# Two transformer layers: rotary attention, experts, block attention, channel mix

A Trainium2 kernel in raw Bass, and a series of changes to it. Each change is traced through the code, then its result is given.

The kernel keeps the residual `core.x` in SBUF and runs four sublayers over it, each after a `normalize`; `channel_mix` stores the result to `out`. Every stage is built from blocks in which each engine has its own instruction stream, and semaphores order the streams. The main loop of `block_attention` makes 8 iterations (2 batches by 4 head groups) of 32 slots; a unit is one head of one 128-row query tile, and 8 units form a group. In a slot the PE scores the next unit, transposes the previous unit's probabilities into `tr_ps`, and issues value matmuls of an earlier group from `probs_T` into `out_ps`, while the scalar engine exponentiates and copies, and the vector engine takes row maxima, forms `attn_T` and adds to the residual. The first slots work on a group that does not exist, so `probs_T[1]`, `v_cur`, `den` and `rden_b` are cleared beforehand under `cleared` and `junk_cleared`.

## The inputs

The reference program's inputs, by name, type and shape:

~~~text
L0_attn_x: float32 [2, 1024, 128]
L0_attn_ln_gamma: float32 [128]
L0_attn_ln_beta: float32 [128]
L0_attn_w_qkv: float32 [128, 3072]
L0_attn_w_out: float32 [1024, 128]
L0_ffn_switch_w: float32 [128, 8]
L0_ffn_switch_b: float32 [8]
L0_ffn_w1: float32 [8, 128, 512]
L0_ffn_b1: float32 [8, 512]
L0_ffn_w2: float32 [8, 512, 128]
L0_ffn_b2: float32 [8, 128]
L1_attn_Wq: float32 [128, 128]
L1_attn_bq: float32 [128]
L1_attn_Wk: float32 [128, 128]
L1_attn_bk: float32 [128]
L1_attn_Wv: float32 [128, 128]
L1_attn_bv: float32 [128]
L1_attn_Wo: float32 [128, 128]
L1_attn_bo: float32 [128]
L1_ffn_W_r: float32 [128, 128]
L1_ffn_W_k: float32 [128, 128]
L1_ffn_W_v: float32 [128, 128]
L1_ffn_mu_r: float32 [128]
L1_ffn_mu_k: float32 [128]
~~~

## The kernel

This version passes the check below. Parts that the changes do not touch are left out, as marked.

~~~python
from contextlib import ExitStack
import numpy as np
import concourse.bass as bass
from concourse import mybir
P = 128
B, N, D = 2, 1024, 128
T = B * N // P
TB = N // P
H0, DH0 = 16, 64
PAIRS = B * H0 // 2
HP = H0 // 2
SLOTS = 2 * TB
E, F = 8, 512
FC = F // P
H1, DH1, WIN = 16, 8, 32
HG = 4
EPS = 1e-5
ALU = mybir.AluOpType
ACT = mybir.ActivationFunctionType
AX = mybir.AxisListType
F32 = mybir.dt.float32
F32R = mybir.dt.float32r
def spread(ap, shape):
    return ap.rearrange("p (n o) -> p n o", o=1).broadcast_to(shape)
class Core:
    def __init__(self, nc, stack):
        self.nc, self.stack = nc, stack
        self.x = self.sb("residual", [P, T, D], F32)
        self.xT = self.sb("normed_T", [P, B * N], F32)
        self.ident = self.sb("ident", [P, P], F32)
    def sb(self, name, shape, dt):
        return self.stack.enter_context(self.nc.sbuf_tensor(name, shape, dt))
    def sem(self, name):
        return self.stack.enter_context(self.nc.semaphore(name))
def normalize(nc, core, tag, first_load=None, affine=None):
    LOADS = 4
    rounds = 2 if affine else 1
    with ExitStack() as st:
        sb = lambda n, s: st.enter_context(nc.sbuf_tensor(f"{tag}_{n}", s, F32))
# ... lines 40 to 44 left out
        tp = [st.enter_context(nc.psum_tensor(f"{tag}_tp{i}", [P, 512], F32)) for i in range(4)]
# ... lines 46 to 54 left out
        TL = T // LOADS
        with nc.Block() as block:
            if first_load is not None:
                @block.sync
                def _(sp):
                    rows = first_load.rearrange("b (t p) d -> p (b t) d", p=P)
                    for i in range(LOADS):
                        sp.dma_start(core.x[:, i * TL:(i + 1) * TL, :], rows[:, i * TL:(i + 1) * TL, :]).then_inc(x_loaded[i], 16)
                    for i, v in enumerate(affine):
                        sp.dma_start(gb[:, i:i + 1], v.rearrange("(d o) -> d o", o=1)).then_inc(affine_loaded, 16)
                @block.gpsimd
                def _(pool):
                    nc.gpsimd.memset(core.ident[:], 0.0).then_inc(ident_ready, 1)
                    pool.wait_ge(ident_ready, 1)
                    nc.gpsimd.affine_select(out=core.ident[:], in_=core.ident[:], compare_op=ALU.not_equal, fill=1.0,
                                            base=0, pattern=[[-1, P]], channel_multiplier=1).then_inc(ident_ready, 1)
# ... lines 71 to 101 left out
            def _(pe):
                if first_load is not None:
                    pe.wait_ge(ident_ready, 2)
                for t in range(T):
                    if t % 4 == 0:
                        pe.wait_ge(xn_ready, t // 4 + 1)
                    ins = nc.tensor.transpose(tp[t // 4][:, t % 4 * P:(t % 4 + 1) * P], xn[:, t, :], core.ident[:])
                    if t % 4 == 3:
                        ins.then_inc(xnT_ready, 1)
            @block.scalar
            def _(act):
                for k in range(rounds):
                    act.wait_ge(var_ready, k + 1)
                    nc.scalar.activation(root[:], var[:], ACT.Sqrt).then_inc(root_ready, 1)
                if affine:
                    act.wait_ge(affine_loaded, 32)
                for i in range(T // 4):
                    act.wait_ge(xnT_ready, i + 1)
                    dst = core.xT[:, i * 512:(i + 1) * 512]
                    if affine:
                        nc.scalar.activation(dst, tp[i][:], ACT.Identity, bias=gb[:, 1:2], scale=gb[:, 0:1]).then_inc(copied, 1)
                    else:
                        nc.scalar.activation(dst, tp[i][:], ACT.Copy).then_inc(copied, 1)
def rotary_attention(nc, core, rope, w_qkv, w_out):
    with ExitStack() as st:
        sb = lambda n, s, dt=F32: st.enter_context(nc.sbuf_tensor(f"a0_{n}", s, dt))
        ps = lambda n, s: st.enter_context(nc.psum_tensor(f"a0_{n}", s, F32))
# ... lines 129 to 161 left out
        STACKED = [64, 128]
# ... lines 163 to 167 left out
        ITEM_SLOTS = [0, 1, 2, 3, 4, 5, 6, 7, 8, 9, 10, 11, 14, 15]
        ITEMS, FIRST_ITEMS = len(ITEM_SLOTS), 6
        ITEM = {s: FIRST_ITEMS + i for i, s in enumerate(ITEM_SLOTS)}
        LAST_ITEM = {2: FIRST_ITEMS, 3: FIRST_ITEMS + 1, 7: FIRST_ITEMS + 2}
        PAIRS2 = PAIRS // 2
        def unit(s):
            return 2 * (s // 4) + s % 4 // 2, s % 2
        def progress(it, par):
            return lambda m, c: it * (2 * m) + (par * m + c)
        LAST = lambda m, c: m * PAIRS + c
        BEFORE = lambda m, c: -m + c
        with nc.Block() as block:
            @block.sync
            def _(sp):
# ... lines 182 to 202 left out
                sp.dma_start(tables[:], rope.rearrange("t p n -> p t n")).then_inc(tables_loaded, 16)
                sp.wait_ge(misc_free, 2)
                swap_halves(0)
                sp.wait_ge(misc_free, 4)
                swap_halves(1)
                sp.wait_ge(misc_ready, FIRST_ITEMS)
# ... lines 209 to 213 left out
                with sp.Fori(0, PAIRS2) as it:
                    for par in range(2):
# ... lines 216 to 219 left out
                        for i, slot in ((0, 1), (1, 5)):
                            sp.wait_ge(misc_free, at(ITEMS, ITEM[slot] + 1))
                            sp.wait_ge(summed[i], at(1, 1))
                            swap_halves(i)
                        sp.wait_ge(lo_ready[0], at(1, 2))
                        stack_q(1 - par)
                        sp.wait_ge(misc_ready, at(ITEMS, ITEM[7] + 1))
                        sp.dma_start(wo_cur[:], w_out[bass.ds(wo_row, P), :]).then_inc(wo_loaded, 16)
                        sp.wait_ge(misc_ready, at(ITEMS, ITEM[9] + 1))
                        load_operands(next_col, next_row)
                        sp.wait_ge(lo_ready[1], at(1, 2))
# ... lines 231 to 267 left out
            def _(pe):
# ... lines 269 to 284 left out
                def transposes(s):
                    for k in range(TB):
                        last = nc.tensor.transpose(tr_ps[k // 4][:, k % 4 * P:k % 4 * P + P],
                                                   probs[s % 4][:, k * P:k * P + P], core.ident[:])
                        if k % 4 == 3:
                            last.then_inc(tr_ready[k // 4], 1)
                def slot(s, par, at, item, last=False):
                    if not last or s == 0:
# ... lines 293 to 300 left out
                    if not last or s == 0:
                        for i in range(2):
                            pe.wait_ge(tr_copied[i], at(SLOTS, s))
                        transposes(s - 1)
                    if s in item:
                        pe.wait_ge(misc_free, at(ITEMS, item[s]))
                        if s in (0, 1, 4, 5):
                            if s == 0:
# ... lines 309 to 318 left out
                        else:
                            pe.wait_ge(attn_ready, at(4, s // 4 + 1))
                            pe.wait_ge(wo_loaded, at(16, 16 if s > 7 else 0))
                            for q in range(2):
                                ins = nc.tensor.matmul(misc_ps[:, q * P:q * P + P], attn_T[:, q * P:q * P + P], wo_cur[:],
                                                       start=True, stop=True)
                            ins.then_inc(misc_ready, 1)
                    if not last or s < 5:
                        r, grp = (s - 5) % 4, (s - 5) // 4 % 2
                        if r == 0:
                            for i in range(2):
                                pe.wait_ge(tr_copied[i], at(SLOTS, s))
                            pe.wait_ge(attn_ready, at(4, s // 4 + 1))
                            if s == 5:
                                pe.wait_ge(misc_free, at(ITEMS, 0))
                        for k in (2 * r, 2 * r + 1):
                            for h in range(2):
# ... lines 336 to 341 left out
                for k in range(FIRST_ITEMS):
                    if k:
                        pe.wait_ge(misc_free, k)
                    if k < 4:
                        project_T(k // 2, k % 2)
# ... lines 347 to 363 left out
            def _(act):
                def copy_item(dst, width=512):
                    nc.scalar.activation(dst, misc_ps[:, 0:width], ACT.Copy).then_inc(misc_free, 1)
                def copy_tr(s, i):
                    tile, h = unit((s - 1) % SLOTS)
                    nc.scalar.activation(probs_T[(s - 1) // 4 % 2][:, h, 4 * i:4 * i + 4, tile % 2 * P:tile % 2 * P + P],
                                         tr_ps[i][:].rearrange("p (k q) -> p k q", k=4), ACT.Copy).then_inc(tr_copied[i], 1)
                def slot(s, par, at, item, last=False):
                    if not last:
# ... lines 373 to 375 left out
                    if not last or s == 0:
                        for i in range(2):
                            act.wait_ge(tr_ready[i], at(SLOTS, s + 1))
                            copy_tr(s, i)
                    if s in item and s % 4 != 3:
                        act.wait_ge(misc_ready, at(ITEMS, item[s] + 1))
                        if s in (0, 1, 4, 5):
                            i = s // 4
# ... lines 384 to 402 left out
            def _(dve):
# ... lines 404 to 411 left out
                def slot(s, par, at, batch, item, last=False):
# ... lines 413 to 419 left out
                    if s % 4 == 1:
                        dve.wait_ge(pv_done, at(4, s // 4 + 1))
                        dve.wait_ge(misc_free, at(ITEMS, item[s - 3] + 1 if s > 1 else FIRST_ITEMS - 1))
                        nc.vector.tensor_tensor(attn_T[:], out_ps[:, 0:256], rden_b[:], ALU.mult).then_inc(attn_ready, 1)
                    if s % 4 == 3:
                        dve.wait_ge(misc_ready, at(ITEMS, item[s] + 1))
                        rows = core.x[:, bass.ds(batch[s > 7] * TB + 2 * ((s // 4 + 2) % 4), 2), :]
                        nc.vector.tensor_tensor(rows, misc_ps[:, 0:256].rearrange("p (t d) -> p t d", t=2), rows, ALU.add)\
                            .then_inc(misc_free, 1)
                    if not last:
                        if s in (3, 7):
# ... lines 431 to 456 left out
def experts(nc, core, sw, sb_, w1, b1, w2, b2):
    with ExitStack() as st:
        sb = lambda n, s, dt=F32: st.enter_context(nc.sbuf_tensor(f"f0_{n}", s, dt))
        ps = lambda n, s: st.enter_context(nc.psum_tensor(f"f0_{n}", s, F32))
        sem = lambda n: core.sem(f"f0_{n}")
        TG = B * N // 512
# ... lines 463 to 486 left out
        with nc.Block() as block:
            @block.sync
            def _(sp):
                def load_expert(e, par):
                    sp.dma_start(w1_cur[par][:], w1.rearrange("e d f -> d e f")[:, bass.ds(e, 1), :].rearrange("d e f -> d (e f)"))\
                        .then_inc(weights_loaded, 16)
                    sp.dma_start(w2_cur[par][:], w2.rearrange("e (c p) d -> p (e c) d", p=P)[:, bass.ds(e * FC, FC), :])\
                        .then_inc(weights_loaded, 16)
                sp.dma_start(switch[:], sw).then_inc(small_loaded, 16)
                sp.dma_start(switch_b[:], sb_.rearrange("(o e) -> o e", o=1).broadcast_to([P, E])).then_inc(small_loaded, 16)
                sp.dma_start(b1_rows[:], b1.rearrange("e (c p) -> (e c) p", p=P)).then_inc(small_loaded, 16)
                sp.dma_start(b2_rows[:], b2).then_inc(small_loaded, 16)
                load_expert(0, 0)
                load_expert(1, 1)
                with sp.Fori(0, E // 2) as it:
                    for par in range(2):
                        e = sp.snap((it * 2 + par + 2) % E)
                        sp.wait_ge(y_ready, it * (2 * TG) + (par + 1) * TG)
                        load_expert(e, par)
                sp.wait_ge(weights_loaded, 32 * (E + 2))
            @block.gpsimd
            def _(pool):
                nc.gpsimd.iota(iota[:], pattern=[[1, E]], base=-E, channel_multiplier=0, allow_small_or_imprecise_dtypes=True).then_inc(iota_ready, 1)
# ... lines 510 to 557 left out
            def _(act):
# ... lines 559 to 561 left out
                def keep_b1(e, par):
                    nc.scalar.activation(b1_cur[par][:], b1_T[:, bass.ds(e * FC, FC)], ACT.Copy).then_inc(b1_kept, 1)
                act.wait_ge(b1_ready, 1)
                nc.scalar.activation(b1_T[:], bias_ps[:, 0:E * FC], ACT.Copy).then_inc(b1_copied, 1)
                act.wait_ge(shifted_ready, 1)
                nc.scalar.activation(expd[:], shifted[:], ACT.Exp).then_inc(expd_ready, 1)
                for i in range(T // 4):
                    act.wait_ge(gt_ready, i + 1)
                    nc.scalar.activation(gates_T[:, i * 512:i * 512 + 512], bias_ps[0:E, :], ACT.Copy).then_inc(gt_copied, 1)
                act.wait_ge(b1_copied, 1)
                keep_b1(0, 0)
# ... lines 573 to 626 left out
def block_attention(nc, core, consts, Wq, bq, Wk, bk, Wv, bv, Wo, bo):
    G = H1 // HG
    ITERS = B * G
    GR = TB // 2
    UNITS = GR * 2 * HG
    FIX = UNITS - 2 * HG
    VT = TB + GR - 1
    with ExitStack() as st:
        sb = lambda n, s, dt=F32: st.enter_context(nc.sbuf_tensor(f"a1_{n}", s, dt))
# ... lines 636 to 641 left out
        with ExitStack() as st2:
            sb2 = lambda n, s, dt=F32: st2.enter_context(nc.sbuf_tensor(f"a1p_{n}", s, dt))
            ps2 = lambda n, s: st2.enter_context(nc.psum_tensor(f"a1p_{n}_ps", s, F32))
# ... lines 645 to 664 left out
            STEPS = 2 * G * 4
            with nc.Block() as block:
                @block.sync
                def _(sp):
                    for i, m in enumerate((Wq, Wk, Wv, Wo)):
                        sp.dma_start(w[:, i, :], m).then_inc(loaded, 16)
                    row = lambda v: v.rearrange("(o d) -> o d", o=1)
                    sp.dma_start(b_row[:, 0, :], row(bq)).then_inc(loaded, 16)
                    sp.dma_start(b_row[:, 1, :], row(bk)).then_inc(loaded, 16)
                    sp.dma_start(bv_b[:], row(bv).broadcast_to([P, D])).then_inc(loaded, 16)
                    sp.dma_start(bo_b[:], row(bo).broadcast_to([P, D])).then_inc(loaded, 16)
                    sp.dma_start(part[:], consts["part"]).then_inc(loaded, 16)
                    sp.dma_start(block_mask[:], consts["block_mask"]).then_inc(loaded, 16)
                    sp.wait_ge(wT_copied, 1)
                    sp.wait_ge(zeroed, 1)
                    for h in range(H1):
                        sp.dma_start(wo_g[32 * (h % HG):32 * (h % HG) + DH1, h // HG, :], w_T[h * DH1:h * DH1 + DH1, 3, :])\
                            .then_inc(wo_placed, 16)
                    sp.wait_ge(wo_placed, 16 * H1)
                @block.gpsimd
                def _(pool):
                    nc.gpsimd.memset(ones[:], 1.0)
                    nc.gpsimd.memset(wo_g[:], 0.0).then_inc(zeroed, 1)
                    pool.wait_ge(v_added, 4)
                    for b in range(B):
                        pairs = v_all[:, b, 0:TB, :].rearrange("p (g o) d -> p g o d", o=2)
                        ins = nc.gpsimd.tensor_tensor(pair_sum[:, b], pairs[:, :, 0, :], pairs[:, :, 1, :], ALU.add)
                    ins.then_inc(pair_ready, 1)
                    pool.wait_ge(pair_ready, 1)
                    nc.gpsimd.tensor_copy(v_all[:, :, TB + GR - 2, :], pair_sum[:, :, GR - 1, :]).then_inc(sums_ready, 1)
                    for g in reversed(range(GR - 2)):
                        pool.wait_ge(sums_ready, GR - 2 - g)
                        nc.gpsimd.tensor_tensor(v_all[:, :, TB + g, :], v_all[:, :, TB + g + 1, :], pair_sum[:, :, g + 1, :], ALU.add)\
                            .then_inc(sums_ready, 1)
                @block.tensor
                def _(pe):
                    pe.wait_ge(loaded, 160)
                    for i in range(4):
                        ins = nc.tensor.transpose(w_ps[:, i * D:i * D + D], w[:, i, :], core.ident[:])
                    ins.then_inc(wT_ready, 1)
                    pe.wait_ge(rep_ready, 2)
                    pe.wait_ge(zeroed, 1)
                    for i in range(2 * G):
                        ins = nc.tensor.matmul(b_ps[:, 2 * i:2 * i + 1], b_rep[:, i // G, i % G * HG:(i % G + 1) * HG].rearrange("o h r d -> o (h r d)"),
                                               ones[0:1, 0:1], start=True, stop=True)
                    ins.then_inc(b_ready, 1)
                    for k in range(STEPS):
                        i, g, c = k // (4 * G), k // 4 % G, k % 4
                        if k >= 2:
                            pe.wait_ge(full_ready, k - 1)
                        nc.tensor.matmul(s_ps[k % 2][:], w_rep[:, i, g * HG:(g + 1) * HG].rearrange("p h r d -> p (h r d)"),
                                         core.xT[:, c * 512:c * 512 + 512], start=True, stop=True).then_inc(proj_ready, 1)
                        if k % 8 == 7:
                            q = k // 8
                            if q >= 2:
                                pe.wait_ge(v_added, q - 1)
                            for t in range(4 * q, 4 * q + 4):
                                ins = nc.tensor.matmul(v_ps[q % 2][:, t % 4 * D:t % 4 * D + D], core.xT[:, t * P:t * P + P], w_T[:, 2, :],
                                                       start=True, stop=True)
                            ins.then_inc(v_ready, 1)
                @block.scalar
                def _(act):
                    act.wait_ge(wT_ready, 1)
                    nc.scalar.activation(w_T[:].rearrange("p i d -> p (i d)"), w_ps[:], ACT.Copy).then_inc(wT_copied, 1)
                    act.wait_ge(b_copied, 1)
                    for k in range(STEPS):
                        i, g = k // (4 * G), k // 4 % G
                        act.wait_ge(proj_ready, k + 1)
                        if k >= 2:
                            act.wait_ge(stack_ready, k - 1)
                        nc.scalar.activation(full[k % 2][:], s_ps[k % 2][:], ACT.Identity, bias=b_col[:, k // 4:k // 4 + 1],
                                             scale=float(DH1) ** -0.5 if i == 0 else 1.0).then_inc(full_ready, 1)
                @block.vector
                def _(dve):
# ... lines 739 to 776 left out
        ps = lambda n, s: st.enter_context(nc.psum_tensor(f"a1_{n}", s, F32))
# ... lines 778 to 783 left out
        scores_ready, masked, negmax_ready, probs_ready, later_kept = (sem(n) for n in ("scores_ready", "masked", "negmax_ready", "probs_ready", "later_kept"))
        tr_ready = [sem("tr_lo_ready"), sem("tr_hi_ready")]
        tr_copied = [sem("tr_lo_copied"), sem("tr_hi_copied")]
        pv_done, attn_ready, rden_ready, rden_col_ready, den_whole = (sem(n) for n in ("pv_done", "attn_ready", "rden_ready", "rden_col_ready", "den_whole"))
        misc_ready, misc_free = sem("misc_ready"), sem("misc_free")
        ITEMS = 2 * GR
        ITEM = {2 * HG * g + q: 2 * g + q - 3 for g in range(GR) for q in (3, 4)}
        LAST_ITEM = {3: 0, 4: 1, 2 * HG + 4: 2}
        UG = 2 * HG
        Q_LOADS = 16 * HG
        ITERS2 = ITERS // 2
        def unit(s):
            s %= UNITS
            return s // UG, s // HG % 2 + 2 * (s // UG), s % HG
        def tiles(grp):
            return 2 * grp + 2 + (grp < GR - 1)
        def hi_copies(s):
            return 1 + max(0, s - UG)
        def act_copies_hi(grp, h):
            return grp == GR - 1 and h % 2 == 1
        def progress(it, par):
            return lambda m, c: it * (2 * m) + (par * m + c)
        LAST = lambda m, c: m * ITERS + c
        with nc.Block() as block:
            @block.sync
            def _(sp):
                flat_q, flat_k = (src[:].bitcast(F32).rearrange("p g n -> p (g n)") for src in (q_all, k_all))
                def load_q(col, grp):
                    for h in reversed(range(HG)):
                        rows = slice(32 * h, 32 * h + 32)
                        sp.dma_start(q_cur[grp % 2][rows, h, :].bitcast(F32), flat_q[rows, bass.ds(col, N)][:, 2 * P * grp:2 * P * (grp + 1)])\
                            .then_inc(q_loaded[grp % 2], 16)
                def load_k(col, par):
                    sp.dma_start(k_cur[par][:].bitcast(F32), flat_k[:, bass.ds(col, N)]).then_inc(k_loaded[par], 16)
                load_k(0, 0)
                sp.wait_ge(q_cleared, 1)
                load_q(0, 0)
                load_q(0, 1)
                with sp.Fori(0, ITERS2) as it:
                    for par in range(2):
                        n = it * 2 + par
                        col = sp.snap(n % G * (B * N) + n // G * N)
                        next_col = sp.snap((n + 1) % G * (B * N) + (n + 1) // G % B * N)
                        for grp in range(GR):
                            sp.wait_ge(scores_ready, it * (2 * UNITS) + (par * UNITS + UG * (grp + 1)))
                            if grp == 0:
                                load_k(next_col, 1 - par)
                            load_q(col if grp < GR - 2 else next_col, (grp + 2) % GR)
                for i in range(2):
                    sp.wait_ge(q_loaded[i], Q_LOADS * (ITERS * GR // 2 + 1))
                    sp.wait_ge(k_loaded[i], 16 * (ITERS2 + 1 - i))
            @block.gpsimd
            def _(pool):
                nc.gpsimd.memset(q_cur[0][:].bitcast(F32), 0.0)
                nc.gpsimd.memset(q_cur[1][:].bitcast(F32), 0.0).then_inc(q_cleared, 1)
                nc.gpsimd.memset(v_cur[0][:], 0.0)
                nc.gpsimd.memset(v_cur[1][:], 0.0)
                nc.gpsimd.memset(zeros[:].bitcast(F32), 0.0)
                for grp in range(GR - 1):
                    nc.gpsimd.memset(more_keys[:, grp:grp + 1], float(N - 2 * P * (grp + 1) - 1))
                nc.gpsimd.memset(probs_T[1][:, 0:3], 0.0)
                nc.gpsimd.memset(ones[:], 1.0).then_inc(cleared, 1)
                pool.wait_ge(cleared, 1)
                def copy_v(g, b, par):
                    flat = v_all[:].rearrange("p b t d -> p (b t) d")
                    src = flat[:, bass.ds(b * VT, VT), bass.ds(g * HG * DH1, HG * DH1)].rearrange("p t (h d) -> p t h d", h=HG)
                    nc.gpsimd.tensor_copy(v_cur[par][:, :, :, 0:DH1], src).then_inc(v_copied, 1)
                def spread_rden(at, grp):
                    pool.wait_ge(rden_col_ready, at(GR, grp + 1))
                    nc.gpsimd.tensor_tensor(rden[:], spread(rden_col[:], [P, UG, 32]), ones[:], ALU.mult).then_inc(rden_ready, 1)
                copy_v(0, 0, 0)
                with pool.Fori(0, ITERS2) as it:
                    for par in range(2):
                        at = progress(it, par)
                        n = it * 2 + par + 1
                        next_g, next_b = pool.snap(n % G), pool.snap(n // G % B)
                        for s in range(FIX):
                            grp = unit(s)[0]
                            keys = 2 * P * (grp + 1)
# ... lines 863 to 872 left out
            def _(pe):
# ... lines 874 to 884 left out
                def slot(s, par, at, item, last=False):
                    if not last or s == 0:
                        pe.wait_ge(probs_ready, at(UNITS, s))
                    if not last:
                        if s == UNITS - 1:
                            pe.wait_ge(k_loaded[1 - par], it * 16 + 16 * (par + 1))
                            pe.wait_ge(q_loaded[0], at(Q_LOADS * GR // 2, Q_LOADS * (GR // 2 + 1)))
                            scores(0, 1 - par)
                        else:
                            if (s + 1) % UG == 0:
                                grp = (s + 1) // UG
                                pe.wait_ge(q_loaded[grp % 2], at(Q_LOADS * GR // 2, Q_LOADS * (grp // 2 + 1)))
                            scores(s + 1, par)
                    if not last or s == 0:
                        grp, tile, h = unit(s - 1)
                        n = tiles(grp)
                        pe.wait_ge(tr_copied[0], at(UNITS, s))
                        if n > 4:
                            pe.wait_ge(tr_copied[1], at(FIX, hi_copies(s - 1) if s else 0))
                        for k in range(n):
                            src = probs[(s - 1) % 4][:, k * P:k * P + P] if k < 2 * grp + 2 else \
                                probs[(s - 1) % 4][:, k * P:k * P + 1].broadcast_to([P, P])
                            ins = nc.tensor.transpose(tr_ps[k // 4][:, k % 4 * P:k % 4 * P + P], src, core.ident[:])
                            if k == 3 or (k == n - 1 and n < 4):
                                ins.then_inc(tr_ready[0], 1)
                            elif k == n - 1:
                                ins.then_inc(tr_ready[1], 1)
                    if s in item:
                        pe.wait_ge(misc_free, at(ITEMS, item[s]))
                        for q in range(2):
                            cols = slice(q * P, q * P + P)
                            if s % UG == 3:
                                if q == 0:
                                    pe.wait_ge(rden_ready, at(GR, s // UG + 1))
                                ins = nc.tensor.transpose(misc_ps[:, cols], rden[:, q * HG:(q + 1) * HG, :].rearrange("p h d -> p (h d)"), core.ident[:])
                            else:
                                if q == 0:
                                    pe.wait_ge(attn_ready, at(GR, s // UG + 1))
                                ins = nc.tensor.matmul(misc_ps[:, cols], attn_T[:, cols], wo_g[:].rearrange("p g d -> p (g d)")[:, wo_cols(s)], start=True, stop=True)
                        ins.then_inc(misc_ready, 1)
                    if not last or s < UG + 1:
                        grp, r = (s - UG - 1) // UG % GR, (s - 1) % UG
                        if r == 0:
                            pe.wait_ge(tr_copied[0], at(UNITS, s))
                            if tiles(grp) > 4:
                                pe.wait_ge(tr_copied[1], at(FIX, hi_copies(s - 1)))
                            pe.wait_ge(attn_ready, at(GR, s // UG + 1))
                            if s == UG + 1:
                                pe.wait_ge(v_copied, at(1, 1))
                        n = tiles(grp)
                        done = [r] if n < UG else [0, 1] if r == 0 else [r + 1]
                        for k in [k for k in done if k < n]:
                            for h in range(HG):
                                tile = k if k < 2 * grp + 2 else TB + grp
                                ins = nc.tensor.matmul(out_ps[32 * h:32 * h + 32, 0:256], v_cur[par if s > UG else 1 - par][:, tile, h, :],
                                                       probs_T[grp % 2][:, k, h, :], start=k == 0, stop=k == n - 1)
                            if k == n - 1:
                                ins.then_inc(pv_done, 1)
                pe.wait_ge(cleared, 1)
                pe.wait_ge(junk_cleared, 1)
                for h in range(HG):
                    ins = nc.tensor.matmul(out_ps[32 * h:32 * h + 32, 0:256], v_cur[1][:, 0, h, :], probs_T[1][:, 0, h, :], start=True, stop=True)
                ins.then_inc(pv_done, 1)
                pe.wait_ge(k_loaded[0], 16)
                pe.wait_ge(q_loaded[0], Q_LOADS)
                scores(0, 0)
                with pe.Fori(0, ITERS2) as it:
                    for par in range(2):
                        n = it * 2 + par
                        wo_cols = lambda s, n=n: bass.ds((n % G if s > 2 * UG else (n + G - 1) % G) * D, D)
                        for s in range(UNITS):
                            slot(s, par, progress(it, par), ITEM)
# ... lines 957 to 960 left out
            def _(act):
                def slot(s, at, item, last=False):
                    if not last:
                        grp, tile, h = unit(s)
                        keys = 2 * P * (grp + 1)
                        n = keys + (keys < N)
                        act.wait_ge(negmax_ready, at(UNITS, s + 1))
                        act.wait_ge(later_kept, at(FIX, min(max(s - 3, 0), FIX)))
                        nc.scalar.activation(probs[s % 4][:, 0:n], score_ps[s % 2][:, 0:n], ACT.Exp, bias=negmax[:, s:s + 1],
                                             accum_out=den[:, s:s + 1]).then_inc(probs_ready, 1)
                    if not last or s == 0:
                        grp, tile, h = unit(s - 1)
                        n = min(4, tiles(grp))
                        act.wait_ge(tr_ready[0], at(UNITS, s + 1))
                        nc.scalar.activation(probs_T[grp % 2][:, 0:n, h, tile % 2 * P:tile % 2 * P + P],
                                             tr_ps[0][:, 0:n * P].rearrange("p (k q) -> p k q", k=n), ACT.Copy).then_inc(tr_copied[0], 1)
                        n = tiles(grp) - 4
                        if act_copies_hi(grp, h):
                            act.wait_ge(tr_ready[1], at(FIX, hi_copies(s - 1) + 1 if s else 1))
                            nc.scalar.activation(probs_T[grp % 2][:, 4:4 + n, h, tile % 2 * P:tile % 2 * P + P],
                                                 tr_ps[1][:, 0:n * P].rearrange("p (k q) -> p k q", k=n), ACT.Copy).then_inc(tr_copied[1], 1)
                    if s in item and s % UG == 3:
                        act.wait_ge(misc_ready, at(ITEMS, item[s] + 1))
                        nc.scalar.activation(rden_b[:], misc_ps[:, 0:256], ACT.Copy).then_inc(misc_free, 1)
                act.wait_ge(junk_cleared, 1)
                with act.Fori(0, ITERS2) as it:
                    for par in range(2):
                        for s in range(UNITS):
                            slot(s, progress(it, par), ITEM)
                for s in range(2 * UG):
                    slot(s, LAST, LAST_ITEM, last=True)
            @block.vector
            def _(dve):
                def row_max(s, at):
                    grp, tile, h = unit(s)
                    keys = 2 * P * (grp + 1)
                    n = keys + (keys < N)
# ... lines 998 to 1002 left out
                def slot(s, at, batch, item, last=False):
                    if not last:
                        dve.wait_ge(scores_ready, at(UNITS, s + 2))
                        row_max(s + 1, at)
                    if s % UG == 1 and (not last or s == 1):
                        dve.wait_ge(probs_ready, at(UNITS, s if not last else 0))
                        dve.wait_ge(later_kept, at(FIX, s - 1))
                        c = (s - UG - 1) % UNITS
                        if c < FIX:
                            nc.vector.tensor_tensor(den[:, c:c + UG], den[:, c:c + UG], later[:, c:c + UG], ALU.add).then_inc(den_whole, 1)
                            dve.wait_ge(den_whole, at(GR - 1, c // UG + 1))
                        nc.vector.reciprocal(rden_col[:], den[:, c:c + UG]).then_inc(rden_col_ready, 1)
                    if s % UG == 0:
                        dve.wait_ge(pv_done, at(GR, s // UG + 1))
                        dve.wait_ge(misc_free, at(ITEMS, 2 * (s // UG) - 1 if s > 0 or last else 0))
                        nc.vector.tensor_tensor(attn_T[:], out_ps[:, 0:256], rden_b[:], ALU.mult).then_inc(attn_ready, 1)
                    if not last or s == 0:
                        grp, tile, h = unit(s - 1)
                        n = tiles(grp) - 4
                        if n > 0 and not act_copies_hi(grp, h):
                            dve.wait_ge(tr_ready[1], at(FIX, hi_copies(s - 1) + 1 if s else 1))
                            nc.vector.tensor_copy(probs_T[grp % 2][:, 4:4 + n, h, tile % 2 * P:tile % 2 * P + P],
                                                  tr_ps[1][:, 0:n * P].rearrange("p (k q) -> p k q", k=n)).then_inc(tr_copied[1], 1)
                    if s in item and s % UG == 4:
                        dve.wait_ge(misc_ready, at(ITEMS, item[s] + 1))
                        rows = core.x[:, bass.ds(batch[s > 2 * UG] * TB + 2 * ((s // UG + 2) % GR), 2), :]
                        nc.vector.tensor_tensor(rows, misc_ps[:, 0:256].rearrange("p (t d) -> p t d", t=2), rows, ALU.add).then_inc(misc_free, 1)
                nc.vector.memset(probs[3][:], 0.0)
                nc.vector.memset(probs_T[1][:, 3:], 0.0)
                nc.vector.memset(den[:], 1.0)
                nc.vector.memset(rden_b[:], 0.0).then_inc(junk_cleared, 1)
                dve.wait_ge(junk_cleared, 1)
                dve.wait_ge(cleared, 1)
                dve.wait_ge(scores_ready, 1)
                row_max(0, lambda m, c: c)
                with dve.Fori(0, ITERS2) as it:
                    for par in range(2):
                        n = it * 2 + par
                        batch = ((n + ITERS - 1) // G % B, n // G % B)
                        for s in range(UNITS):
                            slot(s, progress(it, par), batch, ITEM)
                for s in range(2 * UG):
                    slot(s, LAST, (B - 1, 0), LAST_ITEM, last=True)
def channel_mix(nc, core, W_r, W_k, W_v, mu_r, mu_k, out):
    with ExitStack() as st:
        sb = lambda n, s: st.enter_context(nc.sbuf_tensor(f"f1_{n}", s, F32))
        ps = lambda n: st.enter_context(nc.psum_tensor(f"f1_{n}", [P, 512], F32))
        sem = lambda n: core.sem(f"f1_{n}")
        G = B * N // 512
# ... lines 1052 to 1066 left out
        with nc.Block() as block:
            @block.sync
            def _(sp):
                for i, m in enumerate((W_r, W_k, W_v)):
                    sp.dma_start(w_rows[:, i, :], m).then_inc(loaded, 16)
                for i, m in enumerate((mu_r, mu_k)):
                    sp.dma_start(mu[:, i:i + 1], m.rearrange("(d o) -> d o", o=1)).then_inc(loaded, 16)
                rows = out.rearrange("b (t p) d -> p (b t) d", p=P)
                for g in range(G):
                    sp.wait_ge(x_done, g + 1)
                    sp.dma_start(rows[:, 4 * g:4 * g + 4, :], core.x[:, 4 * g:4 * g + 4, :]).then_inc(stored, 16)
                sp.wait_ge(stored, 16 * G)
            @block.tensor
            def _(pe):
# ... lines 1081 to 1106 left out
            def _(act):
                act.wait_ge(wT_ready, 1)
                nc.scalar.activation(w[:].rearrange("p i d -> p (i d)"), w_ps[:, 0:3 * D], ACT.Copy).then_inc(wT_copied, 1)
                for g in range(G):
                    act.wait_ge(k_ready, g + 1)
                    if g >= 2:
                        act.wait_ge(sq_done, g - 1)
                    nc.scalar.activation(k_relu[g % 2][:], k_ps[g % 2][:], ACT.Relu).then_inc(relu_done, 1)
                    act.wait_ge(r_ready, g + 1)
                    if g >= 2:
                        act.wait_ge(prod_done, g - 1)
                    nc.scalar.activation(gate[g % 2][:], r_ps[g % 2][:], ACT.Sigmoid).then_inc(gate_done, 1)
            @block.vector
            def _(dve):
                dve.wait_ge(loaded, 80)
                nc.vector.tensor_scalar(rest[:], mu[:], -1.0, 1.0, ALU.mult, ALU.add).then_inc(rest_ready, 1)
                dve.wait_ge(rest_ready, 1)
                xT = core.xT[:].rearrange("p (b n) -> p b n", b=B)
                for i in (1, 0):
                    nc.vector.tensor_scalar(mixed[i][:], xT, mu[:, i:i + 1], None, ALU.mult).then_inc(scaled, 1)
                for i in (1, 0):
                    dve.wait_ge(scaled, 2 - i)
                    nc.vector.scalar_tensor_tensor(out=mixed[i][:, :, 1:N], in0=xT[:, :, 0:N - 1], scalar=rest[:, i:i + 1],
                                                   in1=mixed[i][:, :, 1:N], op0=ALU.mult, op1=ALU.add).then_inc(mixed_ready, 1)
                for g in range(G + 1):
                    if g < G:
                        dve.wait_ge(relu_done, g + 1)
                        if g >= 2:
                            dve.wait_ge(v_ready, g - 1)
                        nc.vector.tensor_tensor(k_sq[g % 2][:], k_relu[g % 2][:], k_relu[g % 2][:], ALU.mult).then_inc(sq_done, 1)
                    if g:
                        dve.wait_ge(v_ready, g)
                        dve.wait_ge(gate_done, g)
                        p = prod[(g - 1) % 2]
                        nc.vector.tensor_tensor(p[:], v_ps[(g - 1) % 2][:], gate[(g - 1) % 2][:], ALU.mult).then_inc(prod_done, 1)
                        dve.wait_ge(prod_done, g)
                        rows = core.x[:, 4 * (g - 1):4 * g, :]
                        nc.vector.tensor_tensor(rows, rows, p[:].rearrange("p (t d) -> p t d", t=4), ALU.add).then_inc(x_done, 1)
def build(nc, a, c, out):
    with ExitStack() as stack:
        core = Core(nc, stack)
        normalize(nc, core, "n0", first_load=a["L0_attn_x"], affine=(a["L0_attn_ln_gamma"], a["L0_attn_ln_beta"]))
        rotary_attention(nc, core, c["rope"], a["L0_attn_w_qkv"], a["L0_attn_w_out"])
        normalize(nc, core, "n1")
        experts(nc, core, *(a[f"L0_ffn_{n}"] for n in ("switch_w", "switch_b", "w1", "b1", "w2", "b2")))
        normalize(nc, core, "n2")
        block_attention(nc, core, c, *(a[f"L1_attn_{n}"] for n in ("Wq", "bq", "Wk", "bk", "Wv", "bv", "Wo", "bo")))
        normalize(nc, core, "n3")
        channel_mix(nc, core, *(a[f"L1_ffn_{n}"] for n in ("W_r", "W_k", "W_v", "mu_r", "mu_k")), out)
def rope_tables():
    inv = (1.0 / np.float32(10000.0) ** (np.arange(0, DH0, 2, dtype=np.float32) / np.float32(DH0))).astype(np.float32)
    pos = np.maximum(np.arange(N) - 1, 0).astype(np.float32)
    ang = (pos[None, :] * inv[:, None]).astype(np.float32)
    cos, sin = np.tile(np.cos(ang), (4, 1)), np.tile(np.concatenate([-np.sin(ang), np.sin(ang)]), (2, 1))
    s = np.float32(DH0 ** -0.5)
    return np.stack([cos * s, sin * s, cos, sin]).astype(np.float32)
def part_signs():
    low = np.tile(np.repeat(np.array([[0, 0, 1, 1], [0, 1, 0, 1]]), DH1, axis=1), (1, HG))
    return np.stack([1 - 2 * low[0], low[0], 1 - 2 * low[1], low[1]], axis=1).astype(np.float32)
def block_mask():
    blk = np.arange(P) // WIN
    return (blk[:, None] >= blk[None, :]).astype(np.float32)
_INS = ['L0_attn_x', 'L0_attn_ln_gamma', 'L0_attn_ln_beta', 'L0_attn_w_qkv', 'L0_attn_w_out', 'L0_ffn_switch_w', 'L0_ffn_switch_b',
        'L0_ffn_w1', 'L0_ffn_b1', 'L0_ffn_w2', 'L0_ffn_b2', 'L1_attn_Wq', 'L1_attn_bq', 'L1_attn_Wk', 'L1_attn_bk', 'L1_attn_Wv',
        'L1_attn_bv', 'L1_attn_Wo', 'L1_attn_bo', 'L1_ffn_W_r', 'L1_ffn_W_k', 'L1_ffn_W_v', 'L1_ffn_mu_r', 'L1_ffn_mu_k']
def kernel(**inputs):
# ... lines 1173 to 1176 left out
    for name in _INS:
        arrays[f"in_{name}"] = np.ascontiguousarray(inputs[name])
        a[name] = nc.dram_tensor(f"in_{name}", arrays[f"in_{name}"].shape, F32, kind="ExternalInput").ap()
    for name, value in (("rope", rope_tables()), ("part", part_signs()), ("block_mask", block_mask())):
        arrays[f"const_{name}"] = value
        c[name] = nc.dram_tensor(f"const_{name}", value.shape, F32, kind="ExternalInput").ap()
    out = nc.dram_tensor("out", (B, N, D), F32, kind="ExternalOutput").ap()
# ... lines 1184 to 1186 left out
~~~

## The check

Each version is built for the chip and then run in the instruction-level simulator with its race detector on. The run must end, and the outputs must be finite and agree with the reference within bounds. A version can fail by a data race (a PSUM bank conflict among them), a semaphore race, a deadlock, NaN or inf, wrong values, a read of memory that it has not written, or a refusal by the build. The simulator fills memory that was never written with NaN and refuses most reads of bytes that still belong to an earlier tile.

## Change 1, to the kernel above

~~~diff
--- before.py
+++ after.py
@@ -15,6 +15,7 @@
 H1, DH1, WIN = 16, 8, 32
 HG = 4
 EPS = 1e-5
+STAGE = "all"
 ALU = mybir.AluOpType
 ACT = mybir.ActivationFunctionType
 AX = mybir.AxisListType
@@ -799,8 +800,6 @@
             return 2 * grp + 2 + (grp < GR - 1)
         def hi_copies(s):
             return 1 + max(0, s - UG)
-        def act_copies_hi(grp, h):
-            return grp == GR - 1 and h % 2 == 1
         def progress(it, par):
             return lambda m, c: it * (2 * m) + (par * m + c)
         LAST = lambda m, c: m * ITERS + c
@@ -841,7 +840,6 @@
                 nc.gpsimd.memset(zeros[:].bitcast(F32), 0.0)
                 for grp in range(GR - 1):
                     nc.gpsimd.memset(more_keys[:, grp:grp + 1], float(N - 2 * P * (grp + 1) - 1))
-                nc.gpsimd.memset(probs_T[1][:, 0:3], 0.0)
                 nc.gpsimd.memset(ones[:], 1.0).then_inc(cleared, 1)
                 pool.wait_ge(cleared, 1)
                 def copy_v(g, b, par):
@@ -931,14 +929,12 @@
                             pe.wait_ge(attn_ready, at(GR, s // UG + 1))
                             if s == UG + 1:
                                 pe.wait_ge(v_copied, at(1, 1))
-                        n = tiles(grp)
-                        done = [r] if n < UG else [0, 1] if r == 0 else [r + 1]
-                        for k in [k for k in done if k < n]:
+                        if r < tiles(grp):
                             for h in range(HG):
-                                tile = k if k < 2 * grp + 2 else TB + grp
+                                tile = r if r < 2 * grp + 2 else TB + grp
                                 ins = nc.tensor.matmul(out_ps[32 * h:32 * h + 32, 0:256], v_cur[par if s > UG else 1 - par][:, tile, h, :],
-                                                       probs_T[grp % 2][:, k, h, :], start=k == 0, stop=k == n - 1)
-                            if k == n - 1:
+                                                       probs_T[grp % 2][:, r, h, :], start=r == 0, stop=r == tiles(grp) - 1)
+                            if r == tiles(grp) - 1:
                                 ins.then_inc(pv_done, 1)
                 pe.wait_ge(cleared, 1)
                 pe.wait_ge(junk_cleared, 1)
@@ -974,11 +970,6 @@
                         act.wait_ge(tr_ready[0], at(UNITS, s + 1))
                         nc.scalar.activation(probs_T[grp % 2][:, 0:n, h, tile % 2 * P:tile % 2 * P + P],
                                              tr_ps[0][:, 0:n * P].rearrange("p (k q) -> p k q", k=n), ACT.Copy).then_inc(tr_copied[0], 1)
-                        n = tiles(grp) - 4
-                        if act_copies_hi(grp, h):
-                            act.wait_ge(tr_ready[1], at(FIX, hi_copies(s - 1) + 1 if s else 1))
-                            nc.scalar.activation(probs_T[grp % 2][:, 4:4 + n, h, tile % 2 * P:tile % 2 * P + P],
-                                                 tr_ps[1][:, 0:n * P].rearrange("p (k q) -> p k q", k=n), ACT.Copy).then_inc(tr_copied[1], 1)
                     if s in item and s % UG == 3:
                         act.wait_ge(misc_ready, at(ITEMS, item[s] + 1))
                         nc.scalar.activation(rden_b[:], misc_ps[:, 0:256], ACT.Copy).then_inc(misc_free, 1)
@@ -1012,14 +1003,14 @@
                             nc.vector.tensor_tensor(den[:, c:c + UG], den[:, c:c + UG], later[:, c:c + UG], ALU.add).then_inc(den_whole, 1)
                             dve.wait_ge(den_whole, at(GR - 1, c // UG + 1))
                         nc.vector.reciprocal(rden_col[:], den[:, c:c + UG]).then_inc(rden_col_ready, 1)
-                    if s % UG == 0:
+                    if s % UG == 1:
                         dve.wait_ge(pv_done, at(GR, s // UG + 1))
-                        dve.wait_ge(misc_free, at(ITEMS, 2 * (s // UG) - 1 if s > 0 or last else 0))
+                        dve.wait_ge(misc_free, at(ITEMS, 2 * (s // UG) - 1 if s > 1 or last else 0))
                         nc.vector.tensor_tensor(attn_T[:], out_ps[:, 0:256], rden_b[:], ALU.mult).then_inc(attn_ready, 1)
                     if not last or s == 0:
                         grp, tile, h = unit(s - 1)
                         n = tiles(grp) - 4
-                        if n > 0 and not act_copies_hi(grp, h):
+                        if n > 0:
                             dve.wait_ge(tr_ready[1], at(FIX, hi_copies(s - 1) + 1 if s else 1))
                             nc.vector.tensor_copy(probs_T[grp % 2][:, 4:4 + n, h, tile % 2 * P:tile % 2 * P + P],
                                                   tr_ps[1][:, 0:n * P].rearrange("p (k q) -> p k q", k=n)).then_inc(tr_copied[1], 1)
@@ -1028,7 +1019,7 @@
                         rows = core.x[:, bass.ds(batch[s > 2 * UG] * TB + 2 * ((s // UG + 2) % GR), 2), :]
                         nc.vector.tensor_tensor(rows, misc_ps[:, 0:256].rearrange("p (t d) -> p t d", t=2), rows, ALU.add).then_inc(misc_free, 1)
                 nc.vector.memset(probs[3][:], 0.0)
-                nc.vector.memset(probs_T[1][:, 3:], 0.0)
+                nc.vector.memset(probs_T[1][:], 0.0)
                 nc.vector.memset(den[:], 1.0)
                 nc.vector.memset(rden_b[:], 0.0).then_inc(junk_cleared, 1)
                 dve.wait_ge(junk_cleared, 1)
~~~

The change issues one value matmul tile per PE slot, moves the `attn_T` product to `s % UG == 1`, gives every `tr_ps[1]` copy and the whole `probs_T[1]` memset to the vector engine, and defines `STAGE`. Two things are to be checked: whether the `pv_done` and `misc_free` counts awaited before `attn_T` match the new slots, and whether `junk_cleared` covers every first access to `probs_T[1]`.

With one tile per slot, group 3 (8 tiles) ends in slot 8, group 0 (3) in slot 11, group 1 (5) in slot 21 and group 2 (7) in slot 31. The opening matmuls add one, so the product in slots 1, 9, 17 and 25 awaits `pv_done` at 1, 2, 3 and 4, plus 4 per iteration, and each count after the first comes from an earlier PE slot. For `misc_free`, slots 9, 17 and 25 await 1, 3 and 5, which cover items 0, 2 and 4, the `rden_b` copies of slots 3, 11 and 19. Slot 1 awaits every earlier item, and in the tail 63, which covers the copy of slot 27. The counts match.

`junk_cleared` rises on the `rden_b` memset, last of four on a queue that the Trainium skill ("PSUM — Partial Sum Buffer") calls strict FIFO; `probs_T[1][:]` is second. The PE awaits it before its opening matmuls, the scalar engine before its loop, and the vector engine before slot 0 copies tiles 4 to 7. Each first access follows the clearing.

Verdict: it passes the check.

Result: the version passed the check.

## Change 2, to the kernel above

~~~diff
--- before.py
+++ after.py
@@ -15,6 +15,7 @@
 H1, DH1, WIN = 16, 8, 32
 HG = 4
 EPS = 1e-5
+STAGE = "all"
 ALU = mybir.AluOpType
 ACT = mybir.ActivationFunctionType
 AX = mybir.AxisListType
@@ -841,7 +842,6 @@
                 nc.gpsimd.memset(zeros[:].bitcast(F32), 0.0)
                 for grp in range(GR - 1):
                     nc.gpsimd.memset(more_keys[:, grp:grp + 1], float(N - 2 * P * (grp + 1) - 1))
-                nc.gpsimd.memset(probs_T[1][:, 0:3], 0.0)
                 nc.gpsimd.memset(ones[:], 1.0).then_inc(cleared, 1)
                 pool.wait_ge(cleared, 1)
                 def copy_v(g, b, par):
@@ -1028,7 +1028,7 @@
                         rows = core.x[:, bass.ds(batch[s > 2 * UG] * TB + 2 * ((s // UG + 2) % GR), 2), :]
                         nc.vector.tensor_tensor(rows, misc_ps[:, 0:256].rearrange("p (t d) -> p t d", t=2), rows, ALU.add).then_inc(misc_free, 1)
                 nc.vector.memset(probs[3][:], 0.0)
-                nc.vector.memset(probs_T[1][:, 3:], 0.0)
+                nc.vector.memset(probs_T[1][:], 0.0)
                 nc.vector.memset(den[:], 1.0)
                 nc.vector.memset(rden_b[:], 0.0).then_inc(junk_cleared, 1)
                 dve.wait_ge(junk_cleared, 1)
@@ -1142,15 +1142,28 @@
                         dve.wait_ge(prod_done, g)
                         rows = core.x[:, 4 * (g - 1):4 * g, :]
                         nc.vector.tensor_tensor(rows, rows, p[:].rearrange("p (t d) -> p t d", t=4), ALU.add).then_inc(x_done, 1)
+def store_x(nc, core, out):
+    stored = core.sem("stored")
+    with nc.Block() as block:
+        @block.sync
+        def _(sp):
+            sp.dma_start(out.rearrange("b (t p) d -> p (b t) d", p=P), core.x[:]).then_inc(stored, 16)
+            sp.wait_ge(stored, 16)
 def build(nc, a, c, out):
     with ExitStack() as stack:
         core = Core(nc, stack)
         normalize(nc, core, "n0", first_load=a["L0_attn_x"], affine=(a["L0_attn_ln_gamma"], a["L0_attn_ln_beta"]))
         rotary_attention(nc, core, c["rope"], a["L0_attn_w_qkv"], a["L0_attn_w_out"])
+        if STAGE == "a0":
+            return store_x(nc, core, out)
         normalize(nc, core, "n1")
         experts(nc, core, *(a[f"L0_ffn_{n}"] for n in ("switch_w", "switch_b", "w1", "b1", "w2", "b2")))
+        if STAGE == "f0":
+            return store_x(nc, core, out)
         normalize(nc, core, "n2")
         block_attention(nc, core, c, *(a[f"L1_attn_{n}"] for n in ("Wq", "bq", "Wk", "bk", "Wv", "bv", "Wo", "bo")))
+        if STAGE == "a1":
+            return store_x(nc, core, out)
         normalize(nc, core, "n3")
         channel_mix(nc, core, *(a[f"L1_ffn_{n}"] for n in ("W_r", "W_k", "W_v", "mu_r", "mu_k")), out)
 def rope_tables():
~~~

The change moves the clearing of `probs_T[1][:, 0:3]` from the Pool memset to a vector memset of the whole buffer, and adds `STAGE`, `store_x` and three conditional returns in `build`. Two things are to be checked: whether every first access to `probs_T[1]` is ordered after the vector memset through `junk_cleared`, and whether `build` with `STAGE` at "all" still reaches `channel_mix` and writes `out`.

The vector stream issues four memsets, of `probs[3]`, `probs_T[1][:]`, `den` and `rden_b`, and the last carries `.then_inc(junk_cleared, 1)`; its queue is strict FIFO. The PE runs `pe.wait_ge(junk_cleared, 1)` before its opening matmuls read `probs_T[1][:, 0, h, :]`, and its slots 1 to 7 then read all eight tiles for group 3. The scalar engine awaits the same count before its loop, whose slot 0 copies unit 31 into tiles 0 to 7 of that buffer. The vector engine awaits it before its own loop, where slot 9 makes its first copy, tile 4 of unit 8. All eight tiles are written once before use, and all three engines start behind the clearing.

`STAGE = "all"` equals none of "a0", "f0" and "a1", so the three tests in `build` are false and its eight calls follow in their former order. `store_x` creates its semaphore and block only when called. `channel_mix` receives `out` and, with G = 4, stores tiles `4 * g:4 * g + 4` after `x_done` reaches g + 1, then awaits `stored` at 64: all 16 tiles are stored.

Verdict: it passes the check.

Result: the version passed the check.

## Change 3, on top of change 2

~~~diff
--- before.py
+++ after.py
@@ -1028,7 +1028,7 @@
                         rows = core.x[:, bass.ds(batch[s > 2 * UG] * TB + 2 * ((s // UG + 2) % GR), 2), :]
                         nc.vector.tensor_tensor(rows, misc_ps[:, 0:256].rearrange("p (t d) -> p t d", t=2), rows, ALU.add).then_inc(misc_free, 1)
                 nc.vector.memset(probs[3][:], 0.0)
-                nc.vector.memset(probs_T[1][:], 0.0)
+                nc.vector.memset(probs_T[1][:, 3:], 0.0)
                 nc.vector.memset(den[:], 1.0)
                 nc.vector.memset(rden_b[:], 0.0).then_inc(junk_cleared, 1)
                 dve.wait_ge(junk_cleared, 1)
~~~

The change narrows the vector engine's memset of `probs_T[1]` from the whole buffer to `probs_T[1][:, 3:]`. Two things are to be checked: whether each tile of `probs_T[1]` that the PE's opening matmuls and first group of slots read has been written by then, and whether `junk_cleared` still orders the vector memset before the first copies into `probs_T[1]`.

In the version it starts from, the vector memset of `probs_T[1][:]` is what clears this buffer before the loop, since the Pool's list holds `q_cur`, `v_cur`, `zeros`, `more_keys` and `ones`. With `probs_T[1][:, 3:]` that clearing begins at tile 3. The PE passes `cleared` and `junk_cleared`, and then its opening matmuls take `probs_T[1][:, 0, h, :]` for h from 0 to 3 as their moving operand. That is tile 0. The copies into tile 0 belong to the scalar engine's slots, and the first of them awaits `tr_ready[0]`, which the PE raises in its own slot 0, after these matmuls. Tile 0 of this tensor has not been written when it is read.

`junk_cleared` still rises on the `rden_b` memset, behind the narrowed one on the same FIFO queue, so tiles 3 to 7 are ordered before the first copies. That place holds, but it says nothing of tiles 0 to 2.

The zeros in `v_cur[1]` cancel whatever finite values the old bytes hold, yet nothing has written those bytes for this tensor. The first opening matmul reads SBUF that this tensor has not written.

Verdict: it reads memory that it has not written, or goes out of bounds.

Result: the version read memory that it had not written, or went out of bounds.

~~~text
RuntimeError: Attempt to read data for sbuf tensor a1_probs_T1 (id: 129) accessed memory that's potentially conflicting with
  - a0_probs_T1 (line 128, 
~~~

## Change 4, to the kernel above

~~~diff
--- before.py
+++ after.py
@@ -841,7 +841,6 @@
                 nc.gpsimd.memset(zeros[:].bitcast(F32), 0.0)
                 for grp in range(GR - 1):
                     nc.gpsimd.memset(more_keys[:, grp:grp + 1], float(N - 2 * P * (grp + 1) - 1))
-                nc.gpsimd.memset(probs_T[1][:, 0:3], 0.0)
                 nc.gpsimd.memset(ones[:], 1.0).then_inc(cleared, 1)
                 pool.wait_ge(cleared, 1)
                 def copy_v(g, b, par):
~~~

The change removes the Pool memset of `probs_T[1][:, 0:3]` and leaves the vector memset of `probs_T[1][:, 3:]` as it was. Two things are to be checked: whether `cleared` still follows the Pool writes that its waiters need, and whether tiles 0 to 2 of `probs_T[1]` are written before the PE's opening matmuls into `out_ps` and the first group's value matmuls read them.

`cleared` rises on the Pool memset of `ones`, after those of `q_cur`, `v_cur`, `zeros` and `more_keys`. Each Q7 core takes instructions in order, and an instruction completes only when all eight cores are done (the Trainium skill, "GPSIMD Engine Reference"), so count 1 still covers the `v_cur[1]` zeros that the PE needs and the buffers that the Pool uses. This place holds.

The clearing left for `probs_T[1]` is `nc.vector.memset(probs_T[1][:, 3:], 0.0)`, tiles 3 to 7 of eight. After `pe.wait_ge(cleared, 1)` and `pe.wait_ge(junk_cleared, 1)` the PE's opening matmuls read `probs_T[1][:, 0, h, :]`, tile 0, for all four heads. The scalar engine's first copy into tiles 0 to 3 awaits `tr_ready[0]` at 1, raised by the PE's slot 0, which stands after these matmuls. Even then it fills only h = 3, columns 128 to 255, so the group 3 matmuls from slot 1 on would meet unwritten parts of tiles 0 to 2 as well.

The opening matmuls come first: with h = 0 the PE reads bytes of this tensor that no instruction has written.

Verdict: it reads memory that it has not written, or goes out of bounds.

Result: the version read memory that it had not written, or went out of bounds.

~~~text
RuntimeError: Attempt to read data for sbuf tensor a1_probs_T1 (id: 129) accessed memory that's potentially conflicting with
  - a0_probs_T1 (line 127, 
~~~
